# A change to a kernel

A Trainium2 kernel in Tile for eight cores. Each change is traced through the code before it is run; then its result is given, and at the end why.

## The inputs

From the reference program:

~~~python
kernel_name = 'mk_adaln_d1_jaxref_r8_0d9c51'
~~~

The reference program's inputs, by name, type and shape, before any split over the cores:

~~~text
L0_attn_x: bfloat16 [2, 1024, 256]
L0_attn_Wq: bfloat16 [256, 256]
L0_attn_bq: bfloat16 [256]
L0_attn_Wk: bfloat16 [256, 256]
L0_attn_bk: bfloat16 [256]
L0_attn_Wv: bfloat16 [256, 256]
L0_attn_bv: bfloat16 [256]
L0_attn_Wo: bfloat16 [256, 256]
L0_attn_bo: bfloat16 [256]
L0_ffn_gate_w: bfloat16 [32, 256]
L0_ffn_w1: bfloat16 [32, 256, 176]
L0_ffn_w2: bfloat16 [32, 176, 256]
L0_ffn_w3: bfloat16 [32, 256, 176]
L0_ffn_sw1: bfloat16 [256, 352]
L0_ffn_sw2: bfloat16 [352, 256]
L0_ffn_sw3: bfloat16 [256, 352]
L0_c: bfloat16 [2, 256]
L0_wmod: bfloat16 [256, 1536]
~~~

## The kernel

This version passes the check below. Lines that stand in the diff are not repeated here, as marked.

~~~python
import numpy as np
import concourse.bass as bass
import concourse.tile as tile
from concourse import mybir
import ml_dtypes
BF = mybir.dt.bfloat16
F32 = mybir.dt.float32
ACTF = mybir.ActivationFunctionType
ALU = mybir.AluOpType
AX = mybir.AxisListType
GROUPS = [list(range(8))]
NE = 32
NI = 176
# ... lines 14 to 71 stand in the diff
    from contextlib import ExitStack
    with ExitStack() as st:
        sb = st.enter_context(tc.sbuf_pool(name="sb", bufs=1))
        wk = st.enter_context(tc.sbuf_pool(name="wk", bufs=2))
        ps = st.enter_context(tc.psum_pool(name="ps", bufs=1))
        def big(name):
# ... lines 78 to 116 stand in the diff
        nc.sync.dma_start(out=bvc[:], in_=ins["L0_attn_bv"].rearrange("(j p) -> p j", p=128))
        bor = sb.tile([1, 256], BF, name="bor")
        nc.sync.dma_start(out=bor[:], in_=ins["L0_attn_bo"].rearrange("(o m) -> o m", o=1))
        gw = sb.tile([32, 256], BF, name="gw")
        nc.sync.dma_start(out=gw[:], in_=ins["L0_ffn_gate_w"][:, :])
        cwt = sb.tile([128, 2, 16], F32, name="cwt")
        nc.sync.dma_start(out=cwt[:], in_=cw_d[bass.ds(pid, 1), :, :, :].rearrange("g p a k -> p (g a) k"))
        negi = sb.tile([128, 32], F32, name="negi")
# ... lines 125 to 368 stand in the diff
            ndone = 0
            hts = {}
            def l1(gi):
                hh = big("hh")
                for wi in range(2):
                    for j in range(2):
                        if gi == 16:
# ... lines 376 to 382 stand in the diff
                    nc.vector.tensor_tensor(out=hw[:, 32 * NI:34 * NI], in0=hh[:, 512:864], in1=s[:], op=ALU.mult)
                else:
# ... lines 385 to 391 stand in the diff
                for i, c in enumerate(chunks):
                    hts[c] = hTm[:, i, :]
                for i, c in enumerate(chunks):
                    w = min(128, 34 * NI - c * 128)
                    nc.tensor.transpose(ptm[0:w, i * 128:(i + 1) * 128], hw[:, c * 128:c * 128 + w], ident)
                w = min(128, 34 * NI - chunks[-1] * 128)
                if w < 128:
                    for i, c in enumerate(chunks):
                        ww = min(128, 34 * NI - c * 128)
                        nc.scalar.copy(hTm[0:ww, i, :], ptm[0:ww, i * 128:(i + 1) * 128])
                else:
                    nc.scalar.copy(hTm[:, 0:len(chunks), :], ptm[:, 0:len(chunks) * 128].rearrange("p (c t) -> p c t", t=128))
            state = {"n": 0}
            def l2(chunks):
                for c in chunks:
                    w = min(128, 34 * NI - c * 128)
                    nc.tensor.matmul(y[:, 0:256], lhsT=hts[c][0:w, :], rhs=w2s[0:w, c, :], start=state["n"] == 0, stop=state["n"] == 46)
                    state["n"] += 1
            l1(16)
            l1(0)
            tr([44, 45, 46])
            pend = [[44, 45, 46]]
            avail = 0
            for gi in range(1, 17):
                if gi < 16:
                    l1(gi)
                while (avail + 4) * 128 <= gi * 2 * NI:
                    ch = list(range(avail, avail + 4))
                    tr(ch)
                    pend.append(ch)
                    avail += 4
                    if len(pend) > 1:
                        l2(pend.pop(0))
            while pend:
                l2(pend.pop(0))
            assert avail == 44, avail
            yo = wk.tile([128, 256], F32, name="yo")
            ob = wk.tile([128, 256], BF, name="ob")
            nc.vector.tensor_tensor(out=yo[:], in0=y[:, 0:256], in1=gab[:, 1, b, :], op=ALU.mult)
            nc.vector.tensor_tensor(out=ob[:], in0=yo[:], in1=x1[:, b, :], op=ALU.add)
            coll(every[:, b], ob[:], repeat="R p f -> S p R f")
# ... lines 433 to 435 stand in the diff
~~~

## The check

Each version is built for the chip and then run in the instruction-level simulator with its race detector on. The run must end, and the outputs must be finite and agree with the reference within bounds. A version can fail by a data race, a semaphore race, a deadlock, NaN or inf, wrong values, a read of memory that it has not written, or a refusal by the build. The simulator fills memory that was never written with NaN and refuses most reads of bytes that still belong to an earlier tile. Tile gives a tile its slot at its first write; tiles of one tag take their slots in the order in which the code first writes them, while other ready work may be reordered; a deadlock over slots is found when the kernel is built. The race detector takes semaphore waits and drains, with what follows from them, as order. Queue order serves between TensorE's matmuls and transposes, except in the row-tile case below; on another engine it does not order a compute instruction's write after an earlier compute instruction's read, whatever the distance. It also counts as data races, when nothing orders them, two engines on one PSUM bank and 32-partition quadrant, reads included; two matmuls from different row tiles of one tiling mode into one bank and quadrant; and two Pool instructions in which different Q7 cores both read or both write the same 16 partitions, the cores being counted from each operand's start partition. A wait on an engine's compute instruction covers its earlier compute instructions. Most reads of SBUF or PSUM bytes last written under another tensor's name are refused, padding included.

## Change 1, to the kernel above

~~~diff
--- before.py
+++ after.py
@@ -14,58 +14,63 @@
 CAP = 256.0
 TINY = float(np.finfo(np.float32).tiny)
 def input_shard_spec():
+    ax = ("core_a", "core_b", "hbm")
     return {
-        "L0_attn_Wq": (None, ("core_b", "hbm")),
-        "L0_attn_Wk": (None, ("core_b", "hbm")),
-        "L0_attn_Wv": (None, ("core_b", "hbm")),
-        "L0_attn_bq": (("core_b", "hbm"),),
-        "L0_attn_bk": (("core_b", "hbm"),),
+        "L0_attn_Wq": (None, ax),
+        "L0_attn_Wk": (None, ax),
+        "L0_attn_Wv": (None, ax),
+        "L0_attn_bq": (ax,),
+        "L0_attn_bk": (ax,),
     }
 def _tables():
+    bf = ml_dtypes.bfloat16
     ratio = np.float32(2.0 ** (-8.0 / 16))
     slopes = (ratio ** np.arange(1, 17, dtype=np.float32)).astype(np.float32)
     dist = np.arange(1 - 1024, 1, dtype=np.float32)
-    kaug = np.zeros((4, 128, 1024), np.float32)
-    for g in range(4):
-        for h in range(4):
-            v = (slopes[4 * g + h] * dist).astype(np.float32)
-            hi = v.astype(ml_dtypes.bfloat16).astype(np.float32)
+    auxr = np.zeros((8, 7, 1024), np.float32)
+    for g in range(8):
+        auxr[g, 0] = 1.0
+        for h in range(2):
+            v = (np.float32(4.0) * slopes[2 * g + h] * dist).astype(np.float32)
+            hi = v.astype(bf).astype(np.float32)
             r = v - hi
-            mid = r.astype(ml_dtypes.bfloat16).astype(np.float32)
+            mid = r.astype(bf).astype(np.float32)
             lo = r - mid
-            kaug[g, 32 * h + 16] = hi
-            kaug[g, 32 * h + 17] = mid
-            kaug[g, 32 * h + 18] = lo
-            kaug[g, 32 * h + 19] = 1.0
-    qaug = np.zeros((128, 1), np.float32)
-    for h in range(4):
-        qaug[32 * h + 16:32 * h + 19] = 1.0
+            auxr[g, 1 + 3 * h] = hi
+            auxr[g, 2 + 3 * h] = mid
+            auxr[g, 3 + 3 * h] = lo
+    auxl = np.zeros((7, 128), np.float32)
+    for h in range(2):
+        q0, k0 = 32 * h, 64 + 32 * h
+        auxl[0, q0 + 16:q0 + 19] = 1.0
+        auxl[0, k0 + 19:k0 + 22] = 1.0
+        auxl[1 + 3 * h, q0 + 19] = -1.0
+        for i in range(3):
+            auxl[1 + 3 * h + i, k0 + 16 + i] = 1.0
     cw = np.zeros((8, 2, 16), np.float32)
     for p in range(8):
-        cw[p, 0, 0:16:2] = np.arange(8) < p
-        cw[p, 1, 0:16:2] = 1.0
-        cw[p, 1, 1:16:2] = np.arange(8) < p
+        cw[p, 0, 0:8] = np.arange(8) < p
+        cw[p, 1, 0:8] = 1.0
+        cw[p, 1, 8:16] = np.arange(8) < p
     ident = np.eye(128, dtype=np.float32)
     neg = -30000.0
     mkq = np.triu(np.full((128, 128), neg, np.float32), 1)
     mkk = np.tril(np.full((128, 128), neg, np.float32), -1)
     tri = np.triu(np.ones((128, 128), np.float32), 1)
     ones = np.ones((128, 128), np.float32)
-    mats = np.stack([ident, -ident, mkq, mkk, tri, ones], axis=1)
+    sel = np.zeros((128, 128), np.float32)
+    for h in range(2):
+        sel[32 * h:32 * h + 16, h] = 1.0
+    mats = np.stack([ident, mkk, ones, tri, sel, -ident, mkq], axis=1)
     cw = np.ascontiguousarray(np.broadcast_to(cw[:, None], (8, 128, 2, 16)))
-    return (
-        kaug.astype(ml_dtypes.bfloat16),
-        qaug,
-        cw,
-        mats.astype(ml_dtypes.bfloat16),
-    )
+    return auxr.astype(bf), auxl.astype(bf), cw, mats.astype(bf)
 def kernel(tc, ins, outs):
     nc = tc.nc
     x = ins["L0_attn_x"]
     out = outs[0]
-    kaug_np, qaug_np, cw_np, mats_np = _tables()
-    kaug_d = nc.inline_tensor(kaug_np, name="kaugtab")
-    qaug_d = nc.inline_tensor(qaug_np, name="qaugtab")
+    auxr_np, auxl_np, cw_np, mats_np = _tables()
+    auxr_d = nc.inline_tensor(auxr_np, name="auxrtab")
+    auxl_d = nc.inline_tensor(auxl_np, name="auxltab")
     cw_d = nc.inline_tensor(cw_np, name="cwtab")
     negi_d = nc.inline_tensor(np.ascontiguousarray(np.broadcast_to(-np.arange(1, 33, dtype=np.float32), (128, 32))), name="negitab")
     mats_d = nc.inline_tensor(mats_np, name="matstab")
@@ -78,39 +83,33 @@
             return ps.tile([128, 1024], F32, name=name, tag="big", bufs=2)
         def sm(name, dt=F32):
             return ps.tile([128, 512 if dt == F32 else 1024], dt, name=name, tag="sm", bufs=4)
+        def coll(dst, src, **kw):
+            with tc.collective(replica_groups=GROUPS, shared_outs=[dst], sems=1) as cc:
+                (r,) = cc.sems
+                inc = cc.remote_dma_broadcast_einops(dst, src, remote_sem=r, **kw)
+                cc.wait_inc(r, inc, acquire=[dst])
         pid = nc.sync.partition_id()
-        bmy = nc.sync.snap(pid // 4)
-        gmy = nc.sync.snap(pid % 4)
-        xm = sb.tile([128, 8, 256], BF, name="xm")
-        xsrc = x[bass.ds(bmy, 1), :, :].rearrange("b (t p) d -> p (b t) d", p=128)
-        for q in range(2):
-            nc.sync.dma_start(out=xm[:, 4 * q:4 * q + 4, :], in_=xsrc[:, 4 * q:4 * q + 4, :])
-        mats = sb.tile([128, 6, 128], BF, name="mats")
+        xo = sb.tile([128, 2, 256], BF, name="xo")
+        nc.sync.dma_start(out=xo[:], in_=x[:, bass.ds(pid * 128, 128), :].rearrange("b p d -> p b d"))
+        c2 = sb.tile([2, 256], BF, name="c2")
+        nc.scalar.dma_start(out=c2[:], in_=ins["L0_c"][:, :])
+        mats = sb.tile([128, 7, 128], BF, name="mats")
         nc.scalar.dma_start(out=mats[:], in_=mats_d[:, :, :])
-        ident, nident, mkq, mkk, tri, ones = [mats[:, i, :] for i in range(6)]
-        c3 = sb.tile([3, 256], BF, name="c3")
-        nc.scalar.dma_start(out=c3[0:2, :], in_=ins["L0_c"][:, :])
-        nc.sync.dma_start(out=c3[2:3, :], in_=ins["L0_c"][bass.ds(bmy, 1), :])
+        ident, mkk, ones, tri, sel, nident, mkq = [mats[:, i, :] for i in range(7)]
         wmod = sb.tile([128, 2, 1536], BF, name="wmod")
         wmsrc = ins["L0_wmod"].rearrange("(j p) m -> p j m", p=128)
         nc.scalar.dma_start(out=wmod[:, :, 0:512], in_=wmsrc[:, :, 0:512])
-        wqkv = sb.tile([128, 3, 2, 64], BF, name="wqkv")
+        auxr = sb.tile([7, 1024], BF, name="auxr")
+        nc.sync.dma_start(out=auxr[:], in_=auxr_d[bass.ds(pid, 1), :, :].rearrange("g p t -> p (g t)"))
+        auxl = sb.tile([7, 128], BF, name="auxl")
+        nc.scalar.dma_start(out=auxl[:], in_=auxl_d[:, :])
+        brow = sb.tile([1, 2, 32], BF, name="brow")
+        wqkv = sb.tile([128, 3, 2, 32], BF, name="wqkv")
         for i, n in enumerate(["Wq", "Wk", "Wv"]):
-            nc.scalar.dma_start(out=wqkv[:, i], in_=ins["L0_attn_" + n].rearrange("(j p) m -> p j m", p=128))
-        kaug = sb.tile([128, 1024], BF, name="kaug")
-        nc.sync.dma_start(out=kaug[:], in_=kaug_d[bass.ds(gmy, 1), :, :].rearrange("g p t -> p (g t)"))
-        qaug = sb.tile([128, 1], F32, name="qaug")
-        nc.scalar.dma_start(out=qaug[:], in_=qaug_d[:, :])
-        bqk = sb.tile([128, 2], BF, name="bqk")
-        nc.gpsimd.memset(bqk[:], 0.0)
+            nc.sync.dma_start(out=wqkv[:, i], in_=ins["L0_attn_" + n].rearrange("(j p) m -> p j m", p=128))
         for i, n in enumerate(["bq", "bk"]):
-            for h in range(4):
-                nc.gpsimd.dma_start(
-                    out=bqk[32 * h:32 * h + 16, i:i + 1],
-                    in_=ins["L0_attn_" + n][16 * h:16 * h + 16].rearrange("(p o) -> p o", o=1))
+            nc.sync.dma_start(out=brow[:, i, :], in_=ins["L0_attn_" + n].rearrange("(o m) -> o m", o=1))
         nc.scalar.dma_start(out=wmod[:, :, 512:1536], in_=wmsrc[:, :, 512:1536])
-        xo = sb.tile([128, 2, 256], BF, name="xo")
-        nc.sync.dma_start(out=xo[:], in_=x[:, bass.ds(pid * 128, 128), :].rearrange("b p d -> p b d"))
         wo = sb.tile([128, 2, 256], BF, name="wo")
         nc.sync.dma_start(out=wo[:], in_=ins["L0_attn_Wo"].rearrange("(j p) m -> p j m", p=128))
         bvc = sb.tile([128, 2], BF, name="bvc")
@@ -125,244 +124,295 @@
         nc.sync.dma_start(out=negi[:], in_=negi_d[:, :])
         w13 = sb.tile([128, 2, 32, 352], BF, name="w13")
         w2s = sb.tile([128, 47, 256], BF, name="w2s")
-        for e0 in range(0, 32, 8):
+        sw13 = sb.tile([128, 2, 2, 352], BF, name="sw13")
+        w2flat = ins["L0_ffn_w2"].rearrange("e i d -> (e i) d")
+        def load_w13(e0):
             for wi, n in enumerate(["w1", "w3"]):
                 nc.sync.dma_start(
                     out=w13[:, wi, e0:e0 + 8, :],
                     in_=ins["L0_ffn_" + n][e0:e0 + 8].rearrange("e (p j) i -> p e (j i)", j=2))
-        sw13 = sb.tile([128, 2, 2, 352], BF, name="sw13")
+        def load_w2(c0):
+            nc.sync.dma_start(out=w2s[:, c0:c0 + 11, :],
+                              in_=w2flat[c0 * 128:(c0 + 11) * 128, :].rearrange("(c p) d -> p c d", p=128))
         for wi, n in enumerate(["sw1", "sw3"]):
             nc.sync.dma_start(out=sw13[:, wi], in_=ins["L0_ffn_" + n].rearrange("(p j) i -> p j i", j=2))
-        w2flat = ins["L0_ffn_w2"].rearrange("e i d -> (e i) d")
-        for c0 in range(0, 44, 11):
-            nc.sync.dma_start(out=w2s[:, c0:c0 + 11, :],
-                              in_=w2flat[c0 * 128:(c0 + 11) * 128, :].rearrange("(c p) d -> p c d", p=128))
         nc.sync.dma_start(out=w2s[:, 44:46, :], in_=ins["L0_ffn_sw2"][0:256, :].rearrange("(c p) d -> p c d", p=128))
         nc.sync.dma_start(out=w2s[0:96, 46, :], in_=ins["L0_ffn_sw2"][256:352, :])
+        for i in range(4):
+            load_w13(8 * i)
+            load_w2(11 * i)
         mhalf = sb.tile([128, 8], F32, name="mhalf")
         nc.vector.memset(mhalf[:], -0.5)
-        wqp = sb.tile([128, 2, 2, 128], BF, name="wqp")
-        nc.gpsimd.memset(wqp[:], 0.0)
-        for j in range(2):
-            nc.gpsimd.tensor_scalar(
-                out=wqp[:, 0, j].rearrange("p (h r) -> p h r", h=4)[:, :, 0:16],
-                in0=wqkv[:, 0, j].rearrange("p (h r) -> p h r", h=4),
-                scalar1=0.25, scalar2=1.0, op0=ALU.mult, op1=ALU.mult)
-            nc.gpsimd.tensor_copy(
-                out=wqp[:, 1, j].rearrange("p (h r) -> p h r", h=4)[:, :, 0:16],
-                in_=wqkv[:, 1, j].rearrange("p (h r) -> p h r", h=4))
-        qb = sb.tile([128, 2], F32, name="qb")
-        nc.vector.tensor_scalar(out=qb[:, 0:1], in0=bqk[:, 0:1], scalar1=0.25, scalar2=qaug[:, 0:1], op0=ALU.mult, op1=ALU.add)
-        nc.vector.tensor_copy(out=qb[:, 1:2], in_=bqk[:, 1:2])
-        th = sb.tile([3, 256], F32, name="th")
-        nc.scalar.activation(th[:], c3[:], ACTF.Tanh, scale=0.5)
-        sc = sb.tile([3, 256], BF, name="sc")
-        nc.vector.scalar_tensor_tensor(out=th[:], in0=th[:], scalar=1.0, in1=c3[:], op0=ALU.add, op1=ALU.mult)
+        wqp = sb.tile([128, 2, 128], BF, name="wqp")
+        nc.vector.memset(wqp[:], 0.0)
+        vau = []
+        for b in range(2):
+            v = sb.tile([128, 8, 2, 17], BF, name="vau%d" % b)
+            nc.gpsimd.memset(v[:], 1.0)
+            vau.append(v)
+        th = sb.tile([2, 256], F32, name="th")
+        nc.scalar.activation(th[:], c2[:], ACTF.Tanh, scale=0.5)
+        sc = sb.tile([2, 256], BF, name="sc")
+        nc.vector.scalar_tensor_tensor(out=th[:], in0=th[:], scalar=1.0, in1=c2[:], op0=ALU.add, op1=ALU.mult)
         nc.vector.tensor_scalar_mul(out=sc[:], in0=th[:], scalar1=0.5)
         ptp = sm("ptp", BF)
         for j in range(2):
-            nc.tensor.transpose(ptp[:, 4 * j:4 * j + 3], sc[:, j * 128:(j + 1) * 128], ident[0:3, 0:3])
-        scT = sb.tile([128, 2, 4], BF, name="scT")
-        nc.vector.tensor_copy(out=scT[:, :, 0:3], in_=ptp[:, 0:8].rearrange("p (j k) -> p j k", j=2)[:, :, 0:3])
+            nc.tensor.transpose(ptp[:, 4 * j:4 * j + 2], sc[:, j * 128:(j + 1) * 128], ident[0:2, 0:2])
+        scT = sb.tile([128, 2, 2], BF, name="scT")
+        nc.vector.tensor_copy(out=scT[:], in_=ptp[:, 0:8].rearrange("p (j k) -> p j k", j=2)[:, :, 0:2])
         pm1 = sm("pm1")
         for k in range(4):
             for j in range(2):
-                nc.tensor.matmul(pm1[:, 4 * k:4 * k + 3], lhsT=wmod[:, j, k * 128:(k + 1) * 128], rhs=scT[:, j, 0:3], start=j == 0, stop=j == 1)
-        sac = sb.tile([128, 2], F32, name="sac")
-        cac = sb.tile([128, 2], F32, name="cac")
-        pm1v = pm1[:, 0:16].rearrange("p (k r) -> p k r", k=4)
-        nc.vector.tensor_copy(out=sac[:], in_=pm1v[:, 0:2, 2])
-        nc.vector.tensor_scalar_add(out=cac[:], in0=pm1v[:, 2:4, 2], scalar1=1.0)
+                nc.tensor.matmul(pm1[:, 2 * k:2 * k + 2], lhsT=wmod[:, j, k * 128:(k + 1) * 128], rhs=scT[:, j, :], start=j == 0, stop=j == 1)
+        sac = sb.tile([128, 2, 2], F32, name="sac")
+        cac = sb.tile([128, 2, 2], F32, name="cac")
+        pm1v = pm1[:, 0:8].rearrange("p (k j r) -> p k j r", k=2, j=2)
+        nc.vector.tensor_copy(out=sac[:], in_=pm1v[:, 0])
+        nc.vector.tensor_scalar_add(out=cac[:], in0=pm1v[:, 1], scalar1=1.0)
         def layernorm(src, dst, nt, tag):
             stt = sb.tile([128, nt, 6], F32, name="stt" + tag)
             mv = sb.tile([128, nt, 2], F32, name="mv" + tag)
             rs = sb.tile([128, nt], F32, name="rs" + tag)
-            step = min(4, nt)
-            for t0 in range(0, nt, step):
-                for t in range(t0, t0 + step):
-                    nc.vector.bn_stats(out=stt[:, t, :], in_=src[:, t, :])
-                    nc.vector.bn_aggr(out=mv[:, t, :], in_=stt[:, t, :])
-                nc.vector.tensor_scalar_add(out=rs[:, t0:t0 + step], in0=mv[:, t0:t0 + step, 1], scalar1=1e-5)
-                nc.gpsimd.tensor_tensor(out=rs[:, t0:t0 + step], in0=rs[:, t0:t0 + step], in1=mhalf[:, 0:step], op=ALU.pow)
-                for t in range(t0, t0 + step):
-                    nc.vector.tensor_scalar(out=dst(t), in0=src[:, t, :], scalar1=mv[:, t, 0:1], scalar2=rs[:, t:t + 1], op0=ALU.subtract, op1=ALU.mult)
-        xn = sb.tile([128, 8, 256], BF, name="xn")
-        layernorm(xm, lambda t: xn[:, t, :], 8, "a")
-        hT = sb.tile([128, 2, 1024], BF, name="hT")
-        for hf in range(2):
-            for j in range(2):
-                pt = sm("pt", BF)
+            for t in range(nt):
+                nc.vector.bn_stats(out=stt[:, t, :], in_=src(t))
+                nc.vector.bn_aggr(out=mv[:, t, :], in_=stt[:, t, :])
+            nc.vector.tensor_scalar_add(out=rs[:], in0=mv[:, :, 1], scalar1=1e-5)
+            nc.gpsimd.tensor_tensor(out=rs[:], in0=rs[:], in1=mhalf[:, 0:nt], op=ALU.pow)
+            for t in range(nt):
+                nc.vector.tensor_scalar(out=dst(t), in0=src(t), scalar1=mv[:, t, 0:1], scalar2=rs[:, t:t + 1], op0=ALU.subtract, op1=ALU.mult)
+        hTall = []
+        for b in range(2):
+            xn = sb.tile([128, 256], BF, name="xn%d" % b)
+            layernorm(lambda t: xo[:, b, :], lambda t: xn[:], 1, "a%d" % b)
+            pt = sm("pt", BF)
+            hTo = sb.tile([128, 2, 128], BF, name="hTo%d" % b)
+            for j in range(2):
+                nc.tensor.transpose(pt[:, j * 128:(j + 1) * 128], xn[:, j * 128:(j + 1) * 128], ident)
+            nc.vector.tensor_scalar(out=hTo[:, 0, :], in0=pt[:, 0:128], scalar1=cac[:, 0, b:b + 1], scalar2=sac[:, 0, b:b + 1], op0=ALU.mult, op1=ALU.add)
+            nc.scalar.activation(hTo[:, 1, :], pt[:, 128:256], ACTF.Identity, scale=cac[:, 1, b:b + 1], bias=sac[:, 1, b:b + 1])
+            ha = sb.tile([128, 8, 256], BF, name="hTall%d" % b)
+            coll(ha[:], hTo[:].rearrange("p j t -> p (j t)"), repeat="R p f -> S p R f")
+            hTall.append(ha)
+        for i in range(2):
+            nc.vector.tensor_copy(
+                out=wqp[:, :, 64 * i:64 * i + 64].rearrange("p j (h r) -> p j h r", h=2)[:, :, :, 0:16],
+                in_=wqkv[:, i].rearrange("p j (h r) -> p j h r", h=2))
+            nc.vector.tensor_copy(
+                out=auxl[0:1, 64 * i:64 * i + 64].rearrange("p (h r) -> p h r", h=2)[:, :, 0:16],
+                in_=brow[:, i, :].rearrange("p (h r) -> p h r", h=2))
+        qT, kT = [], []
+        for b in range(2):
+            q = sb.tile([64, 1024], BF, name="qT%d" % b)
+            k = sb.tile([64, 1024], BF, name="kT%d" % b)
+            for hf in range(2):
+                cs = slice(hf * 512, hf * 512 + 512)
+                pqk = sm("pqk")
+                nc.tensor.matmul(pqk[:], lhsT=auxl[:, :], rhs=auxr[:, cs], start=True, stop=False)
+                for j in range(2):
+                    nc.tensor.matmul(pqk[:].rearrange("p (r t) -> p r t", r=4), lhsT=wqp[:, j, :],
+                                     rhs=hTall[b][:, 4 * hf:4 * hf + 4, j * 128:(j + 1) * 128], start=False, stop=j == 1)
+                nc.vector.tensor_copy(out=q[:, cs], in_=pqk[0:64, :])
+                nc.scalar.copy(k[:, cs], pqk[64:128, :])
+            pv = sm("pv")
+            for t in range(8):
+                for j in range(2):
+                    nc.tensor.matmul(pv[:, t * 32:(t + 1) * 32], lhsT=hTall[b][:, t, j * 128:(j + 1) * 128], rhs=wqkv[:, 2, j], start=j == 0, stop=j == 1)
+            nc.vector.tensor_copy(out=vau[b][:, :, :, 0:16], in_=pv[:, 0:256].rearrange("p (t h r) -> p t h r", t=8, h=2))
+            qT.append(q)
+            kT.append(k)
+        ENG = [mybir.EngineType.PE, mybir.EngineType.Activation, mybir.EngineType.DVE]
+        def scores_ok(b):
+            sq = wk.tile([64, 2, 1024], BF, name="sq")
+            nc.vector.tensor_tensor(out=sq[:, 0, :], in0=qT[b][:], in1=qT[b][:], op=ALU.mult)
+            nc.vector.tensor_tensor(out=sq[:, 1, :], in0=kT[b][:], in1=kT[b][:], op=ALU.mult)
+            pn = sm("pn")
+            for w in range(2):
+                for t in range(8):
+                    nc.tensor.matmul(pn[:, w * 16 + t * 2:w * 16 + t * 2 + 2], lhsT=sq[:, w, t * 128:(t + 1) * 128], rhs=sel[0:64, 0:2], start=True, stop=True)
+            mx = sb.tile([128, 2], BF, name="mx%d" % b)
+            nc.vector.tensor_reduce(out=mx[:], in_=pn[:, 0:32].rearrange("p (w t) -> p w t", w=2), axis=AX.X, op=ALU.max)
+            for w in range(2):
+                nc.tensor.matmul(pn[0:1, 128 + w * 128:256 + w * 128], lhsT=mx[:, w:w + 1], rhs=ident, start=True, stop=True)
+            m1 = sb.tile([1, 2], F32, name="m1%d" % b)
+            nc.vector.tensor_reduce(out=m1[:], in_=pn[0:1, 128:384].rearrange("p (w t) -> p w t", w=2), axis=AX.X, op=ALU.max)
+            ok = sb.tile([1, 1], mybir.dt.int32, name="ok%d" % b)
+            nc.vector.scalar_tensor_tensor(out=m1[:, 0:1], in0=m1[:, 0:1], scalar=1.0, in1=m1[:, 1:2], op0=ALU.mult, op1=ALU.mult)
+            nc.vector.tensor_scalar(out=ok[:], in0=m1[:, 0:1], scalar1=57600.0, scalar2=None, op0=ALU.is_le)
+            return ok
+        def attend(b, q, ctx, tag):
+            pT = {}
+            pctx, pcv = {}, {}
+            for h in range(2):
+                pctx[h] = sm("pctx")
+                pcv[h] = pctx[h][:, 0:136].rearrange("p (t r) -> p t r", t=8)
+            combos = [[(0, 0)], [(0, 1), (0, 7)], [(0, 2), (0, 6)], [(0, 3), (0, 5)], [(0, 4), (1, 4)],
+                      [(1, 0)], [(1, 1), (1, 7)], [(1, 2), (1, 6)], [(1, 3), (1, 5)]]
+            ndone = {}
+            def pvs(combo):
+                for h, ki in combo:
+                    pT_done = pT[(h, ki)]
+            for ci, combo in enumerate(combos):
+                sp = big("sp")
+                p = wk.tile([128, 1024], BF, name="pT%d" % ci, bufs=1)
+                off = 0
+                for h, ki in combo:
+                    hp = slice(32 * h, 32 * h + 32)
+                    n = 1024 - ki * 128
+                    pT[(h, ki)] = p[:, off:off + n]
+                    c0 = 0
+                    while c0 < n:
+                        w = min(n - c0, 512 - (off + c0) % 512)
+                        first = c0 == 0
+                        nc.tensor.matmul(sp[:, off + c0:off + c0 + w], lhsT=kT[b][hp, ki * 128:(ki + 1) * 128],
+                                         rhs=q[hp, ki * 128 + c0:ki * 128 + c0 + w], start=True, stop=not first)
+                        if first:
+                            nc.tensor.matmul(sp[:, off:off + 128], lhsT=ident, rhs=mkk, start=False, stop=True)
+                        c0 += w
+                    off += n
+                nc.scalar.activation(p[:, 0:off], sp[:, 0:off], ACTF.Exp, scale=0.25)
+                if ci in (4, 8):
+                    h = 0 if ci == 4 else 1
+                    for qi in range(8):
+                        for kk in range(qi + 1):
+                            nc.tensor.matmul(pcv[h][:, qi, :], lhsT=pT[(h, kk)][:, (qi - kk) * 128:(qi - kk + 1) * 128],
+                                             rhs=vau[b][:, kk, h, :], start=kk == 0, stop=kk == qi)
+                    rl = wk.tile([128, 8], F32, name="rl")
+                    nc.vector.reciprocal(out=rl[:], in_=pcv[h][:, :, 16])
+                    nc.vector.tensor_tensor(out=ctx[:, :, 16 * h:16 * h + 16], in0=pcv[h][:, :, 0:16],
+                                            in1=rl[:].unsqueeze(2).to_broadcast([128, 8, 16]), op=ALU.mult)
+        def true_max(b):
+            mcol = wk.tile([128, 8, 64], BF, name="mcol", bufs=1)
+            nc.vector.memset(mcol[:], 0.0)
+            mf = wk.tile([128, 1], F32, name="mf")
+            for h in range(2):
+                hp = slice(32 * h, 32 * h + 32)
+                for qi in range(8):
+                    sp = big("sp")
+                    n = (qi + 1) * 128
+                    for c0 in range(0, n, 512):
+                        w = min(512, n - c0)
+                        nc.tensor.matmul(sp[:, c0:c0 + w], lhsT=qT[b][hp, qi * 128:(qi + 1) * 128], rhs=kT[b][hp, c0:c0 + w], start=True, stop=c0 + w < n)
+                    nc.tensor.matmul(sp[:, n - 128:n], lhsT=ident, rhs=mkq, start=False, stop=True)
+                    nc.vector.tensor_reduce(out=mf[:], in_=sp[:, 0:n], axis=AX.X, op=ALU.max)
+                    c = 32 * h + 20
+                    nc.vector.tensor_copy(out=mcol[:, qi, c:c + 1], in_=mf[:])
+                    nc.vector.tensor_tensor(out=mcol[:, qi, c + 1:c + 2], in0=mf[:], in1=mcol[:, qi, c:c + 1], op=ALU.subtract)
+            q2 = wk.tile([64, 1024], BF, name="qT2", bufs=1)
+            for hf in range(2):
+                pmx = sm("pmx")
                 for t in range(4):
-                    nc.tensor.transpose(pt[:, t * 128:(t + 1) * 128], xn[:, 4 * hf + t, j * 128:(j + 1) * 128], ident)
-                if j == 0:
-                    nc.vector.tensor_scalar(out=hT[:, j, hf * 512:hf * 512 + 512], in0=pt[:, 0:512], scalar1=cac[:, j:j + 1], scalar2=sac[:, j:j + 1], op0=ALU.mult, op1=ALU.add)
-                else:
-                    nc.scalar.activation(hT[:, j, hf * 512:hf * 512 + 512], pt[:, 0:512], ACTF.Identity, scale=cac[:, j:j + 1], bias=sac[:, j:j + 1])
-        qT = sb.tile([128, 1024], BF, name="qT")
-        kT = sb.tile([128, 1024], BF, name="kT")
-        for hf in range(2):
-            cs = slice(hf * 512, hf * 512 + 512)
-            pk = sm("pk")
-            for j in range(2):
-                nc.tensor.matmul(pk[:], lhsT=wqp[:, 1, j], rhs=hT[:, j, cs], start=j == 0, stop=j == 1)
-            nc.vector.scalar_tensor_tensor(out=kT[:, cs], in0=pk[:], scalar=qb[:, 1:2], in1=kaug[:, cs], op0=ALU.add, op1=ALU.add)
-            pq = sm("pq")
-            for j in range(2):
-                nc.tensor.matmul(pq[:], lhsT=wqp[:, 0, j], rhs=hT[:, j, cs], start=j == 0, stop=j == 1)
-            nc.scalar.activation(qT[:, cs], pq[:], ACTF.Identity, bias=qb[:, 0:1])
-        vau = sb.tile([128, 8, 4, 17], BF, name="vau")
-        nc.gpsimd.memset(vau[:], 1.0)
-        pv = sm("pv")
-        for t in range(8):
-            for j in range(2):
-                nc.tensor.matmul(pv[:, t * 64:(t + 1) * 64], lhsT=hT[:, j, t * 128:(t + 1) * 128], rhs=wqkv[:, 2, j], start=j == 0, stop=j == 1)
-        nc.vector.tensor_copy(out=vau[:, :, :, 0:16], in_=pv[:].rearrange("p (t h r) -> p t h r", t=8, h=4))
-        mcol = sb.tile([128, 8, 128], BF, name="mcol")
-        nc.gpsimd.memset(mcol[:], 0.0)
-        qT2 = sb.tile([128, 1024], BF, name="qT2")
-        ctx = sb.tile([128, 8, 64], BF, name="ctx")
-        for h in range(4):
-            hp = slice(32 * h, 32 * h + 32)
-            for qi in range(8):
-                sp = big("sp")
-                n = (qi + 1) * 128
-                for c0 in range(0, n, 512):
-                    w = min(512, n - c0)
-                    nc.tensor.matmul(sp[:, c0:c0 + w], lhsT=qT[hp, qi * 128:(qi + 1) * 128], rhs=kT[hp, c0:c0 + w], start=True, stop=c0 + w < n)
-                nc.tensor.matmul(sp[:, n - 128:n], lhsT=ident, rhs=mkq, start=False, stop=True)
-                nc.vector.tensor_reduce(out=mcol[:, qi, 32 * h + 19:32 * h + 20], in_=sp[:, 0:n], axis=AX.X, op=ALU.max)
-        for hf in range(2):
-            pmx = sm("pmx")
-            for t in range(4):
-                nc.tensor.matmul(pmx[:, t * 128:(t + 1) * 128], lhsT=mcol[:, 4 * hf + t, :], rhs=nident, start=True, stop=True)
-            nc.vector.tensor_tensor(out=qT2[:, hf * 512:hf * 512 + 512], in0=pmx[:], in1=qT[:, hf * 512:hf * 512 + 512], op=ALU.add)
-        rl = sb.tile([128, 4, 8], F32, name="rl")
-        for h in range(4):
-            hp = slice(32 * h, 32 * h + 32)
-            pT = []
-            pctx = sm("pctx")
-            pcv = pctx[:, 0:136].rearrange("p (t r) -> p t r", t=8)
-            for ki in range(8):
-                sp = big("sp")
-                n = 1024 - ki * 128
-                for c0 in range(0, n, 512):
-                    w = min(512, n - c0)
-                    nc.tensor.matmul(sp[:, c0:c0 + w], lhsT=kT[hp, ki * 128:(ki + 1) * 128], rhs=qT2[hp, ki * 128 + c0:ki * 128 + c0 + w], start=True, stop=c0 > 0)
-                    if c0 == 0:
-                        nc.tensor.matmul(sp[:, 0:128], lhsT=ident, rhs=mkk, start=False, stop=True)
-                p = wk.tile([128, n], BF, name="pT%d" % ki)
-                nc.scalar.activation(p[:], sp[:, 0:n], ACTF.Exp)
-                pT.append(p)
-                qi = ki
-                for kk in range(qi + 1):
-                    nc.tensor.matmul(pcv[:, qi, :], lhsT=pT[kk][:, (qi - kk) * 128:(qi - kk + 1) * 128], rhs=vau[:, kk, h, :], start=kk == 0, stop=kk == qi)
-            nc.vector.reciprocal(out=rl[:, h, :], in_=pcv[:, :, 16])
-            nc.vector.tensor_tensor(out=ctx[:, :, 16 * h:16 * h + 16], in0=pcv[:, :, 0:16],
-                                    in1=rl[:, h, :].unsqueeze(2).to_broadcast([128, 8, 16]), op=ALU.mult)
+                    nc.tensor.matmul(pmx[0:64, t * 128:(t + 1) * 128], lhsT=mcol[:, 4 * hf + t, :], rhs=nident, start=True, stop=True)
+                nc.vector.tensor_tensor(out=q2[:, hf * 512:hf * 512 + 512], in0=pmx[0:64, :], in1=qT[b][:, hf * 512:hf * 512 + 512], op=ALU.add)
+            return q2
+        ctxs = [sb.tile([128, 8, 32], BF, name="ctx%d" % b) for b in range(2)]
+        def attention(b):
+            ok = scores_ok(b)
+            attend(b, qT[b], ctxs[b], "m")
+            okr = nc.values_load(ok[0:1, 0:1], engines=ENG, min_val=0, max_val=1)
+            with tc.If(okr < 1):
+                attend(b, true_max(b), ctxs[b], "f")
         scB = sb.tile([128, 2, 2, 128], BF, name="scB")
-        for j in range(2):
-            nc.vector.tensor_copy(out=scB[:, j], in_=scT[:, j, 0:2].unsqueeze(2).to_broadcast([128, 2, 128]))
         gab = sb.tile([128, 2, 2, 256], F32, name="gab")
-        gs = sb.tile([128, 2, 256], F32, name="gs")
-        g2 = sb.tile([128, 2, 256], F32, name="g2")
-        for gi, off in enumerate([512, 1280]):
-            pg = sm("pg")
-            for b in range(2):
-                for j in range(2):
-                    nc.tensor.matmul(pg[:, b * 256:(b + 1) * 256], lhsT=scB[:, j, b], rhs=wmod[:, j, off:off + 256], start=j == 0, stop=j == 1)
-            pgv = pg[:].rearrange("p (b d) -> p b d", b=2)
-            nc.vector.tensor_scalar_mul(out=g2[:], in0=pgv, scalar1=2.0)
-            nc.vector.tensor_scalar(out=gs[:], in0=g2[:], scalar1=0.0, scalar2=-0.5, op0=ALU.is_ge, op1=ALU.add)
-            nc.vector.scalar_tensor_tensor(out=g2[:], in0=g2[:], scalar=-1.0, in1=g2[:], op0=ALU.mult, op1=ALU.max)
-            nc.vector.scalar_tensor_tensor(out=gab[:, gi], in0=g2[:], scalar=0.5, in1=gs[:], op0=ALU.max, op1=ALU.mult)
-        pm2 = sm("pm2")
-        for k, off in enumerate([768, 1024]):
-            for jd in range(2):
-                for j in range(2):
-                    nc.tensor.matmul(pm2[:, (2 * k + jd) * 4:(2 * k + jd) * 4 + 2],
-                                     lhsT=wmod[:, j, off:off + 256].rearrange("p (q j) -> p j q", j=2)[:, jd, :],
-                                     rhs=scT[:, j, 0:2], start=j == 0, stop=j == 1)
         sbc = sb.tile([128, 2, 2], F32, name="sbc")
         cbc = sb.tile([128, 2, 2], F32, name="cbc")
-        pm2v = pm2[:, 0:16].rearrange("p (k j r) -> p k j r", k=2, j=2)
-        nc.vector.tensor_copy(out=sbc[:], in_=pm2v[:, 0, :, 0:2])
-        nc.vector.tensor_scalar_add(out=cbc[:], in0=pm2v[:, 1, :, 0:2], scalar1=1.0)
-        pgt = sm("pgt", BF)
-        for j in range(2):
-            nc.tensor.transpose(pgt[:, j * 32:(j + 1) * 32], gw[:, :].rearrange("e (q j) -> e j q", j=2)[:, j, :], ident[0:32, 0:32])
         gT = sb.tile([128, 2, 32], BF, name="gT")
-        nc.vector.tensor_copy(out=gT[:], in_=pgt[:, 0:64].rearrange("p (j e) -> p j e", j=2))
-        cr = sb.tile([128, 8, 64], BF, name="cr")
-        def coll(dst, src, **kw):
-            with tc.collective(replica_groups=GROUPS, shared_outs=[dst], sems=1) as cc:
-                (r,) = cc.sems
-                inc = cc.remote_dma_broadcast_einops(dst, src, remote_sem=r, **kw)
-                cc.wait_inc(r, inc, acquire=[dst])
-        coll(cr[:], ctx[:], rearrange="R p S f -> S p R f")
-        cT = sb.tile([128, 2, 2, 128], BF, name="cT")
-        pct = sm("pct", BF)
-        for j in range(2):
-            for b in range(2):
-                nc.tensor.transpose(pct[:, (2 * j + b) * 128:(2 * j + b + 1) * 128],
-                                    cr[:, 4 * b + 2 * j:4 * b + 2 * j + 2, :].rearrange("p r f -> p (r f)"), ident)
-            nc.vector.tensor_scalar(out=cT[:, j].rearrange("p b t -> p (b t)"), in0=pct[:, j * 256:(j + 1) * 256], scalar1=bvc[:, j:j + 1], scalar2=None, op0=ALU.add)
+        bop = sb.tile([1, 256], BF, name="bop")
+        def mod2():
+            for j in range(2):
+                nc.vector.tensor_copy(out=scB[:, j], in_=scT[:, j, :].unsqueeze(2).to_broadcast([128, 2, 128]))
+            gs = sb.tile([128, 2, 256], F32, name="gs")
+            g2 = sb.tile([128, 2, 256], F32, name="g2")
+            for gi, off in enumerate([512, 1280]):
+                pg = sm("pg")
+                for b in range(2):
+                    for j in range(2):
+                        nc.tensor.matmul(pg[:, b * 256:(b + 1) * 256], lhsT=scB[:, j, b], rhs=wmod[:, j, off:off + 256], start=j == 0, stop=j == 1)
+                pgv = pg[:].rearrange("p (b d) -> p b d", b=2)
+                nc.vector.tensor_scalar_mul(out=g2[:], in0=pgv, scalar1=2.0)
+                nc.gpsimd.tensor_scalar(out=gs[:], in0=g2[:], scalar1=0.0, scalar2=-0.5, op0=ALU.is_ge, op1=ALU.add)
+                nc.gpsimd.tensor_scalar(out=gab[:, gi], in0=g2[:], scalar1=-1.0, scalar2=1.0, op0=ALU.mult, op1=ALU.mult)
+                nc.gpsimd.tensor_tensor(out=g2[:], in0=gab[:, gi], in1=g2[:], op=ALU.max)
+                nc.vector.scalar_tensor_tensor(out=gab[:, gi], in0=g2[:], scalar=0.5, in1=gs[:], op0=ALU.max, op1=ALU.mult)
+            pm2 = sm("pm2")
+            for k, off in enumerate([768, 1024]):
+                for jd in range(2):
+                    for j in range(2):
+                        nc.tensor.matmul(pm2[:, (2 * k + jd) * 2:(2 * k + jd) * 2 + 2],
+                                         lhsT=wmod[:, j, off:off + 256].rearrange("p (q j) -> p j q", j=2)[:, jd, :],
+                                         rhs=scT[:, j, :], start=j == 0, stop=j == 1)
+            pm2v = pm2[:, 0:8].rearrange("p (k j r) -> p k j r", k=2, j=2)
+            nc.vector.tensor_copy(out=sbc[:], in_=pm2v[:, 0])
+            nc.vector.tensor_scalar_add(out=cbc[:], in0=pm2v[:, 1], scalar1=1.0)
+            pgt = sm("pgt", BF)
+            for j in range(2):
+                nc.tensor.transpose(pgt[:, j * 32:(j + 1) * 32], gw[:, :].rearrange("e (q j) -> e j q", j=2)[:, j, :], ident[0:32, 0:32])
+            nc.vector.tensor_copy(out=gT[:], in_=pgt[:, 0:64].rearrange("p (j e) -> p j e", j=2))
+            pbo = sm("pbo")
+            for j in range(2):
+                nc.tensor.matmul(pbo[0:1, 0:256], lhsT=bvc[:, j:j + 1], rhs=wo[:, j, :], start=j == 0, stop=False)
+            nc.tensor.matmul(pbo[0:1, 0:256], lhsT=ones[0:1, 0:1], rhs=bor[:, :], start=False, stop=True)
+            nc.vector.tensor_copy(out=bop[:], in_=pbo[0:1, 0:256])
         x1 = sb.tile([128, 2, 256], F32, name="x1")
-        for b in range(2):
+        h2T = [sb.tile([128, 2, 128], BF, name="h2T%d" % b) for b in range(2)]
+        wg = [sb.tile([128, 32], F32, name="wg%d" % b) for b in range(2)]
+        cna = [sb.tile([128, 8, 32], BF, name="cna%d" % b) for b in range(2)]
+        def mid(b):
+            cr = sb.tile([128, 8, 32], BF, name="cr%d" % b)
+            coll(cr[:], ctxs[b][:], rearrange="R p S f -> S p R f")
+            cT = sb.tile([128, 256], BF, name="cT%d" % b)
+            pct = sm("pct", BF)
+            for j in range(2):
+                nc.tensor.transpose(pct[:, j * 128:(j + 1) * 128], cr[:, 4 * j:4 * j + 4, :].rearrange("p r f -> p (r f)"), ident)
+            nc.vector.tensor_copy(out=cT[:], in_=pct[:, 0:256])
             po = sm("po")
-            for j in range(2):
-                nc.tensor.matmul(po[:, 0:256], lhsT=cT[:, j, b, :], rhs=wo[:, j, :], start=j == 0, stop=False)
-            nc.tensor.matmul(po[:, 0:256], lhsT=ones[0:1, :], rhs=bor[:, :], start=False, stop=True)
-            nc.vector.tensor_tensor(out=x1[:, b, :], in0=po[:, 0:256], in1=gab[:, 0, b, :], op=ALU.mult)
-            nc.vector.tensor_tensor(out=x1[:, b, :], in0=x1[:, b, :], in1=xo[:, b, :], op=ALU.add)
-        xn2 = sb.tile([128, 2, 2, 128], BF, name="xn2")
-        layernorm(x1, lambda t: xn2[:, t].rearrange("p j q -> p q j"), 2, "b")
-        h2T = sb.tile([128, 2, 2, 128], BF, name="h2T")
-        for b in range(2):
+            nc.tensor.matmul(po[:, 0:256], lhsT=ones[0:1, :], rhs=bop[:, :], start=True, stop=False)
+            for j in range(2):
+                nc.tensor.matmul(po[:, 0:256], lhsT=cT[:, j * 128:(j + 1) * 128], rhs=wo[:, j, :], start=False, stop=j == 1)
+            xx = x1[:, b, :]
+            nc.vector.tensor_tensor(out=xx, in0=po[:, 0:256], in1=gab[:, 0, b, :], op=ALU.mult)
+            nc.vector.tensor_tensor(out=xx, in0=xx, in1=xo[:, b, :], op=ALU.add)
+            xn2 = sb.tile([128, 2, 128], BF, name="xn2%d" % b)
+            layernorm(lambda t: xx, lambda t: xn2[:].rearrange("p j q -> p q j"), 1, "b%d" % b)
             pt2 = sm("pt2", BF)
             for j in range(2):
-                nc.tensor.transpose(pt2[:, j * 128:(j + 1) * 128], xn2[:, b, j, :], ident)
-                nc.vector.tensor_scalar(out=h2T[:, j, b, :], in0=pt2[:, j * 128:(j + 1) * 128],
+                nc.tensor.transpose(pt2[:, j * 128:(j + 1) * 128], xn2[:, j, :], ident)
+            for j in range(2):
+                nc.vector.tensor_scalar(out=h2T[b][:, j, :], in0=pt2[:, j * 128:(j + 1) * 128],
                                         scalar1=cbc[:, j, b:b + 1], scalar2=sbc[:, j, b:b + 1], op0=ALU.mult, op1=ALU.add)
-        plg = sm("plg")
-        ew = sb.tile([128, 2, 32], F32, name="ew")
-        mk = sb.tile([128, 2, 32], BF, name="mk")
-        m8 = sb.tile([128, 2, 8], F32, name="m8")
-        nm = sb.tile([128, 2], F32, name="nm")
-        ssum = sb.tile([128, 2], F32, name="ssum")
-        for b in range(2):
-            for j in range(2):
-                nc.tensor.matmul(plg[:, b * 32:(b + 1) * 32], lhsT=h2T[:, j, b, :], rhs=gT[:, j, :], start=j == 0, stop=j == 1)
-        key = sb.tile([128, 2, 32], F32, name="key")
-        wg = sb.tile([128, 2, 32], F32, name="wg")
-        nc.vector.tensor_reduce(out=nm[:], in_=plg[:, 0:64].rearrange("p (b e) -> p b e", b=2), axis=AX.X, op=ALU.max, negate=True)
-        for b in range(2):
-            nc.scalar.activation(ew[:, b, :], plg[:, b * 32:(b + 1) * 32], ACTF.Exp, bias=nm[:, b:b + 1], accum_out=ssum[:, b:b + 1])
-        nc.vector.reciprocal(out=ssum[:], in_=ssum[:])
-        for b in range(2):
-            nc.vector.tensor_scalar(out=ew[:, b, :], in0=ew[:, b, :], scalar1=ssum[:, b:b + 1], scalar2=None, op0=ALU.mult)
-            nc.vector.scalar_tensor_tensor(out=key[:, b, :], in0=ew[:, b, :], scalar=TINY, in1=negi[:], op0=ALU.is_lt, op1=ALU.mult)
-            nc.vector.tensor_tensor(out=key[:, b, :], in0=key[:, b, :], in1=ew[:, b, :], op=ALU.add)
-            nc.vector.max(out=m8[:, b, :], in_=key[:, b, :])
-            nc.vector.tensor_scalar(out=mk[:, b, :], in0=key[:, b, :], scalar1=m8[:, b, 5:6], scalar2=None, op0=ALU.is_ge)
-        pcn = sm("pcn")
-        nc.tensor.matmul(pcn[:, 0:64], lhsT=ones, rhs=mk[:].rearrange("p b e -> p (b e)"), start=True, stop=True)
-        cnt = sb.tile([128, 2, 32], BF, name="cnt")
-        nc.vector.tensor_copy(out=cnt[:].rearrange("p b e -> p (b e)"), in_=pcn[:, 0:64])
-        nc.tensor.matmul(pcn[:, 64:128], lhsT=tri, rhs=mk[:].rearrange("p b e -> p (b e)"), start=True, stop=True)
-        cna = sb.tile([128, 8, 2, 32], BF, name="cna")
-        coll(cna[:].rearrange("p r b e -> p r (b e)"), cnt[:].rearrange("p b e -> p (b e)"), repeat="R p f -> S p R f")
-        for b in range(2):
-            nc.vector.tensor_tensor(out=wg[:, b, :], in0=ew[:, b, :], in1=mk[:, b, :], op=ALU.mult)
-        bas = sb.tile([128, 2, 32], F32, name="bas")
-        for b in range(2):
-            tmpc = wk.tile([128, 32, 16], F32, name="tmpc")
-            nc.vector.tensor_tensor(out=tmpc[:], in0=cna[:].rearrange("p r b e -> p e (r b)"),
-                                    in1=cwt[:, b, :].unsqueeze(1).to_broadcast([128, 32, 16]), op=ALU.mult)
-            nc.vector.tensor_reduce(out=bas[:, b, :], in_=tmpc[:], axis=AX.X, op=ALU.add)
-        nc.vector.tensor_tensor(out=bas[:].rearrange("p b e -> p (b e)"), in0=pcn[:, 64:128], in1=bas[:].rearrange("p b e -> p (b e)"), op=ALU.add)
-        nc.vector.scalar_tensor_tensor(out=wg[:], in0=bas[:], scalar=CAP, in1=wg[:], op0=ALU.is_lt, op1=ALU.mult)
+            plg = sm("plg")
+            for j in range(2):
+                nc.tensor.matmul(plg[:, 0:32], lhsT=h2T[b][:, j, :], rhs=gT[:, j, :], start=j == 0, stop=j == 1)
+            ew = sb.tile([128, 32], F32, name="ew%d" % b)
+            mk = sb.tile([128, 32], BF, name="mk%d" % b)
+            m8 = sb.tile([128, 8], F32, name="m8%d" % b)
+            nm = sb.tile([128, 1], F32, name="nm%d" % b)
+            ssum = sb.tile([128, 1], F32, name="ssum%d" % b)
+            key = sb.tile([128, 32], F32, name="key%d" % b)
+            nc.vector.tensor_reduce(out=nm[:], in_=plg[:, 0:32], axis=AX.X, op=ALU.max, negate=True)
+            nc.scalar.activation(ew[:], plg[:, 0:32], ACTF.Exp, bias=nm[:], accum_out=ssum[:])
+            nc.vector.reciprocal(out=ssum[:], in_=ssum[:])
+            nc.vector.tensor_scalar(out=ew[:], in0=ew[:], scalar1=ssum[:], scalar2=None, op0=ALU.mult)
+            nc.vector.scalar_tensor_tensor(out=key[:], in0=ew[:], scalar=TINY, in1=negi[:], op0=ALU.is_lt, op1=ALU.mult)
+            nc.vector.tensor_tensor(out=key[:], in0=key[:], in1=ew[:], op=ALU.add)
+            nc.vector.max(out=m8[:], in_=key[:])
+            nc.vector.tensor_scalar(out=mk[:], in0=key[:], scalar1=m8[:, 5:6], scalar2=None, op0=ALU.is_ge)
+            pcn = sm("pcn")
+            nc.tensor.matmul(pcn[:, 0:32], lhsT=ones, rhs=mk[:], start=True, stop=True)
+            cnt = sb.tile([128, 32], BF, name="cnt%d" % b)
+            nc.vector.tensor_copy(out=cnt[:], in_=pcn[:, 0:32])
+            nc.tensor.matmul(pcn[:, 32:64], lhsT=tri, rhs=mk[:], start=True, stop=True)
+            coll(cna[b][:], cnt[:], repeat="R p f -> S p R f")
+            nc.vector.tensor_tensor(out=wg[b][:], in0=ew[:], in1=mk[:], op=ALU.mult)
+            bas = sb.tile([128, 32], F32, name="bas%d" % b)
+            tmpc = sb.tile([128, 32, 8 + 8 * b], F32, name="tmpc%d" % b)
+            for bb in range(b + 1):
+                nc.vector.tensor_tensor(out=tmpc[:, :, 8 * bb:8 * bb + 8], in0=cna[bb][:].rearrange("p r e -> p e r"),
+                                        in1=cwt[:, b, 8 * bb:8 * bb + 8].unsqueeze(1).to_broadcast([128, 32, 8]), op=ALU.mult)
+            nc.vector.tensor_reduce(out=bas[:], in_=tmpc[:], axis=AX.X, op=ALU.add)
+            nc.vector.tensor_tensor(out=bas[:], in0=pcn[:, 32:64], in1=bas[:], op=ALU.add)
+            nc.vector.scalar_tensor_tensor(out=wg[b][:], in0=bas[:], scalar=CAP, in1=wg[b][:], op0=ALU.is_lt, op1=ALU.mult)
         every = sb.tile([128, 2, 8, 256], BF, name="every")
-        for b in range(2):
+        def experts(b):
             y = sm("y")
             hw = wk.tile([128, 34 * NI], BF, name="hw")
             order = [16] + list(range(16))
@@ -376,7 +426,7 @@
                             rhs = sw13[:, wi, j, :]
                         else:
                             rhs = w13[:, wi, 2 * gi:2 * gi + 2, j * NI:(j + 1) * NI]
-                        nc.tensor.matmul(hh[:, wi * 512:wi * 512 + 352], lhsT=h2T[:, j, b, :], rhs=rhs, start=j == 0, stop=j == 1)
+                        nc.tensor.matmul(hh[:, wi * 512:wi * 512 + 352], lhsT=h2T[b][:, j, :], rhs=rhs, start=j == 0, stop=j == 1)
                 s = wk.tile([128, 352], BF, name="silu", bufs=3)
                 nc.scalar.activation(s[:], hh[:, 0:352], ACTF.Silu)
                 if gi == 16:
@@ -385,7 +435,7 @@
                     for k in range(2):
                         e = 2 * gi + k
                         nc.vector.scalar_tensor_tensor(out=hw[:, e * NI:(e + 1) * NI], in0=hh[:, 512 + k * NI:512 + (k + 1) * NI],
-                                                       scalar=wg[:, b, e:e + 1], in1=s[:, k * NI:(k + 1) * NI], op0=ALU.mult, op1=ALU.mult)
+                                                       scalar=wg[b][:, e:e + 1], in1=s[:, k * NI:(k + 1) * NI], op0=ALU.mult, op1=ALU.mult)
             def tr(chunks):
                 ptm = sm("ptm", BF)
                 hTm = wk.tile([128, 4, 128], BF, name="hTm", bufs=6)
@@ -433,3 +483,10 @@
             ov = out[b].rearrange("(r p) d -> p r d", p=128)
             nc.sync.dma_start(out=ov[:, 0:4], in_=every[:, b, 0:4, :])
             nc.scalar.dma_start(out=ov[:, 4:8], in_=every[:, b, 4:8, :])
+        attention(0)
+        mod2()
+        mid(0)
+        attention(1)
+        mid(1)
+        experts(0)
+        experts(1)
~~~

### Trace

1. The hunks, in order.
 - Tables: `kaug`/`qaug` give way to `auxr` (8,7,1024) and `auxl` (7,128). `cw` is reordered to rank-major per batch, and `mats` grows to 7 blocks.
 - Shards: Wq, Wk, Wv, bq and bk go over all eight cores, two heads each.
 - Loads: `xm` and `kaug` are gone; `xo`, `c2`, `brow` and `auxr` are loaded early.
 - Modulation and layernorm run on own tokens only, and `hTall` arrives by `coll`.
 - Q, K and V go through `pqk` and `pv`. Then come `scores_ok`, `attend`, and `true_max` under `tc.If`.
 - `mod2`, `mid(b)` and `experts(b)` are the old tail split per batch, with the calls at the end.

2. PSUM space. `big` is 128 x 1024 F32, so 4096 bytes, 2 banks, times 2 bufs: 4 banks. `sm` is one bank times 4. The total is 8 of 8, as before.

3. SBUF. The large items in bytes per partition: `w13` 45056, `w2s` 24064, `hw` 2x11968, nine `pT` of 2048, `sq` 2x4096, `hTall` 8192, qT/kT 8192, `every` 8192, `wmod` 6144, `hTm` 6144, `gab`+`gs`+`g2` 8192. With the rest this comes to about 196 to 199 thousand. About 208 KiB, or 212992, is usable. The margin exceeds 5 KiB.

4. Does the sharding match the exchanges? Core p holds columns 32p..32p+31, heads 2p and 2p+1. `auxr[g, ...]` uses `slopes[2 * g + h]` at g = pid, which agrees. `hTall[b][p, R, j*128+t]` is token R*128+t, because `xo` takes `bass.ds(pid * 128, 128)`. The `rhs` slice [128, 4, 128] meets `pqk` viewed as r=4, t=128: 512 columns, one bank.

5. Q and K rows. `wqp` columns 32h..32h+15 are Q and 64+32h.. are K; the padding comes from `nc.vector.memset(wqp[:], 0.0)`. Aux row 0 is ones, so Q rows 16..18 become 1 and K rows 19..21 become 1. Q row 19 is -hi(t), and K rows 16..18 are hi, mid, lo. The score is q·k + v(k) - hi(q), and v carries the factor 4 that `scale=0.25` in the Exp removes. The -hi(q) term is constant along a softmax row. The bias enters row 0 of `auxl` by `out=auxl[0:1, ...]`, after the DMA into the same tile. No row of `q` or `k` is unwritten, since `pqk` covers all 128 partitions.

6. `nc.vector.tensor_copy(out=q...)` reads partitions 0..63 and `nc.scalar.copy(k...)` reads 64..127 of one bank. Those are different quadrants, and the Trainium skill's PSUM page says different quadrants of one bank do not collide. The ScalarE copy moves start partition 64 to 0, a quadrant boundary on both sides.

7. Do different row tiles meet in one bank inside `attend`? Head 0 uses K rows 0..31 and head 1 rows 32..63.
 - ci 0: n=1024, pieces 512 and 512, head 0.
 - ci 1: (0,1) n=896 gives 512+384; (0,7) at off 896 has w = min(128, 512-384) = 128, head 0.
 - ci 3: 640 gives 512+128; (0,5) at 640 has w=384.
 - ci 4: (0,4) fills 0..511 and (1,4) fills 512..1023, so the heads sit in different banks.
 - ci 5..8 are head 1 only.
 Slot reuse, such as ci 4 to ci 6, has the Exp read in between. The suspicion closes on the pairing `[(0, 4), (1, 4)]`, whose lengths are both exactly 512.

8. Accumulation flags in a shared bank. In ci 1, (0,7) starts with `start=True` in bank 1, where 384 finished columns stand. The same PSUM page says `first_mm` clears bits over the whole bank and keeps the data. The following `mkk` matmul with `start=False` touches only columns 896..1023, whose bits were just set. For (0,1), `mkk` follows its first piece before anything else starts in bank 0. In `pcv` the eight groups run one after another, each complete before the next start.

9. PV readiness. At ci 4, head 0 has ki 0,1,7,2,6,3,5,4. At ci 8, head 1 has 4,0,1,7,2,6,3,5. Each `pT%d` has one buffer and its own tag, so ci 4's slice survives to ci 8. `pctx[0]` is first written at ci 4 and `pctx[1]` at ci 8, so no `sm` slot is taken by the early `tile()` calls.

10. Exp without a row maximum. `sel` sums 16 squares per head; `mx` and `m1` take the maxima, and `ok` is 1 when the product is at most 57600. Then |q·k| is at most about 240, or 60 after 0.25. The hi rounding adds about 2 at most: v is about 2893, half a bf16 step is 8, times 0.25. exp(62) is finite in fp32 and bf16, and the diagonal term keeps the denominator above zero. No inf or zero divide follows.

11. `pn` holds columns 0..31, then 128..383 in row 0. The second writes need `mx`, which reads the first, so DVE and TensorE are ordered in that bank.

12. The `tc.If`. Its body uses TensorE, DVE and ScalarE only, and `ENG` loads the register on these three. No collective is inside, so cores may branch differently. `q2` rows 20 and 21 pair with K rows 20 and 21, both 1, and `mcol` is cleared by memset. How `values_load` and the conditional handle the other engines is not in the printed lines.

13. Collectives and slots. `mid(0)` keeps `pcn` in one `sm` slot while `cna` arrives; three slots remain. Each peer sends its `cnt` before `attention(1)`, so no cycle arises. `hTall`, `cr` and `cna` are separate tiles per batch, each filled by `coll`, whose `acquire=[dst]` makes its readers wait.

14. `mid` and `mod2` values. `cr[:, 4j:4j+4, :]` spans 128 features, matching `wo[:, j, :]`. `bop` = bv·Wo + bo equals the old folded bias apart from bf16 rounding. The Pool instructions read `g2`, `gs` and `gab`, all SBUF, on all partitions at start 0, so each core keeps its own 16. |g2| is formed as max(-g2, g2), unchanged in value.

15. Capacity order. For b=1, `cw[p, 1, 0:8] = 1.0` weights batch 0 from `cna[0]`, and 8:16 weights earlier ranks from `cna[1]`. `tmpc1` is 16 wide and both halves are written. For b=0 it is 8 wide with the single bb=0.

16. `experts(b)` now reads `h2T[b]` and `wg[b]`, each written in full in `mid(b)`, called before. `load_w13(8 * i)` and `load_w2(11 * i)` cover experts 0..31 and chunks 0..43.

17. Weighing. No printed line yields a fault. The riskiest accesses are the two-head `sp` tile, closed by the bank split in `[(0, 4), (1, 4)]`, and the runtime branch, whose builder behaviour stays unseen. A small residual is bf16 rounding of `bop` moving an expert choice. The forecast is a pass.

Verdict before the run: it passes the check (chance of passing: 75 in 100).

### Result

The version was refused by the build.

~~~text
AssertionError: tensor_tensor on nc.gpsimd: max with in0 dt.float32, in1 dt.float32 and out dt.float32 has no Pool-engine datapath: with a floating-point out the Pool engine runs only pow, or add, subtract and mult on floating-point inputs (neuron-cc: NCC_IBIR766 "the Pool engine only supports pow/add/subtract/mult for float TensorTensor", or NCC_IXCG966 / NCC_IXCG083 when in0 is a 32- or 64-bit integer); use nc.vector.tensor_tensor
~~~

## Trying a fix

The message names one Pool call: `tensor_tensor` with op max, in0, in1 and out all float32. In a `tensor_tensor`, as the message puts it, a floating-point output leaves that engine only pow, or add, subtract and mult on floating-point inputs. In `mod2`, change 1 writes `nc.gpsimd.tensor_tensor(out=g2[:], in0=gab[:, gi], in1=g2[:], op=ALU.max)`, with `gab` and `g2` both F32 tiles. The old kernel formed the same magnitude on VectorE. Step 14 weighed memory and Q7 cores there, not the operation. The repair here takes the maximum on an engine that has it. VectorE does, and it already reads both tiles next, so only this line moves and the other Pool work stays. The other printed Pool `tensor_tensor`, in `layernorm`, uses pow and is allowed. The two Pool `tensor_scalar` calls stand before the refused line and were not refused.

~~~diff
--- before.py
+++ after.py
@@ -332,5 +332,5 @@
                 nc.gpsimd.tensor_scalar(out=gs[:], in0=g2[:], scalar1=0.0, scalar2=-0.5, op0=ALU.is_ge, op1=ALU.add)
                 nc.gpsimd.tensor_scalar(out=gab[:, gi], in0=g2[:], scalar1=-1.0, scalar2=1.0, op0=ALU.mult, op1=ALU.mult)
-                nc.gpsimd.tensor_tensor(out=g2[:], in0=gab[:, gi], in1=g2[:], op=ALU.max)
+                nc.vector.tensor_tensor(out=g2[:], in0=gab[:, gi], in1=g2[:], op=ALU.max)
                 nc.vector.scalar_tensor_tensor(out=gab[:, gi], in0=g2[:], scalar=0.5, in1=gs[:], op0=ALU.max, op1=ALU.mult)
             pm2 = sm("pm2")
~~~

The same max of -g2 and g2 now runs on an engine that supports it, in the form the message itself proposes. Tile orders the Pool writes before it and the VectorE read after it. No tile, byte or PSUM bank is added. The build stopped inside `mod2`, so `mid`, the expert tail, slot scheduling and the runtime branch are still untried, and a fault hidden there is the main risk. Chance of passing: 77 in 100.

The patched version passed the check.

The pass confirms the cause: moving the max to VectorE cures the fault with the same arithmetic; the patched version was not run on a chip. It gives up only that part of the move to Pool. "already reads both tiles next" is false: the next VectorE instruction reads `g2` and `gs` and writes `gab`. The old one-instruction negate-and-max on VectorE would be another place to mend.

## Why change 1 failed

What decides is which operations the Pool engine has for floating-point operands, and that rule comes from the builder's message. It is applied while the instruction is being built, before any schedule or value matters. Before the change one VectorE `scalar_tensor_tensor` with `op0=ALU.mult, op1=ALU.max` did both the negation and the maximum, so the limit was never met.

On a chip. The build refuses this version, so no program exists and nothing reaches a chip.

The trace in hindsight. Step 14 went wrong. It reached the exact instructions and checked only memory space and the split of partitions among cores ("all SBUF, on all partitions at start 0"), then the value ("|g2| is formed as max(-g2, g2), unchanged in value"). That the Pool engine can do a float max in a `tensor_tensor` was assumed. Its list of reads is off too: Pool writes `gs` and never reads it, which changes nothing in the result. The diff showed the move plainly: a VectorE `op1=ALU.max` removed, a `nc.gpsimd.tensor_tensor` with `op=ALU.max` on F32 tiles added.

Step 3's total is too low, though its conclusion holds. The printed tile shapes, unpadded, sum to about 204 thousand bytes per partition, not 196 to 199 thousand; that still leaves more than 5 KiB of 212992, and the patched version has the same tiles.

Step 10's rounding bound holds. For head 0 the slope is about 0.707 and v reaches about 2893; bf16 spacing there is 16, so half a step is 8, and times 0.25 it is 2, as stated. `sq` and `mx` are also rounded to bf16, which its "about 240" allows for. Neither threatens overflow.

Step 17's "No printed line yields a fault" falls with step 14.

To carry over. When a change moves an elementwise instruction from VectorE to Pool, check its operation and dtypes as well as its memory: by the builder's message a floating-point `tensor_tensor` there may only be pow, add, subtract or mult, so `max` is refused.
